# A change to a kernel

A Trainium2 kernel in raw Bass. Each change is traced through the code before it is run; then its result is given, and at the end why.

## The kernel

This version passes the check below. Parts that the changes do not touch are left out, as marked.

~~~python
from contextlib import ExitStack
import concourse.bass as bass
from concourse import mybir
F32 = mybir.dt.float32
F16 = mybir.dt.float16
I32 = mybir.dt.int32
BF16 = mybir.dt.bfloat16
ALU = mybir.AluOpType
ACT = mybir.ActivationFunctionType
AX = mybir.AxisListType
P = 128
IMAGES, SIDE = 16, 16
TOKENS = IMAGES * SIDE * SIDE
# ... lines 14 to 21 stand in the diff
FF_B = 341
CHUNKS_B = [(0, 128), (128, 128), (256, FF_B - 256)]
DOWN_B = [P, P, FF_B - 2 * P + 1]
ROW_B = P + EXPERTS_B
HEADS, HDIM, WIN = 16, 8, 64
SCALE = HDIM ** -0.5
CHUNKS_C = [(0, 4), (4, 8), (8, 20), (20, 32)]
SUM_TILES = 2
EXPERTS_D, FF_D = 8, 384
GATE_ROWS = 32
CHUNKS_D = FF_D // P
PAIRS = 2 * TOKENS
# ... lines 34 to 39 stand in the diff
COLS_D = 16
RUNS_D = 2 * TILES // COLS_D
# ... lines 42 to 47 stand in the diff
PLACE_SHIFT = 16 * HI_SHIFT
RANK_BITS = [16, 14]
STRIDES = [4 ** k for k in reversed(range(RANK_BITS[0] // 2))]
SEG = TOKENS // 4
HALF = SEG // 2
def constants():
    import numpy as np
    p = np.arange(P)
    j, e = p // EXPERTS_B, p % EXPERTS_B
    parts = {}
    parts["ident"] = np.eye(P)
    parts["same_expert"] = e[:, None] == e[None, :]
    parts["earlier_segment"] = (e[:, None] == e[None, :]) & (j[:, None] < j[None, :])
    parts["head_of_4"] = (p[:, None] // HDIM) % 4 == np.arange(4)[None, :]
    parts["half"] = (p[:, None] // WIN) == np.arange(2)[None, :]
    u = np.arange(TILES)
    parts["token_id"] = ((u // 4 + 8 * (u % 4))[None, :] * P + p[:, None]) - ID_SHIFT
    parts["same_e16"] = p[:, None] % 16 == np.arange(16)[None, :]
    parts["same_slot_hi"] = p[:, None] // 16 == np.arange(8)[None, :]
    parts["tri"] = p[:, None] <= p[None, :]
    parts["rank8"] = np.broadcast_to(EXPERTS_D - np.arange(EXPERTS_D), (P, EXPERTS_D))
# ... lines 69 to 88 left out
    at, cols, n = {}, [], 0
    for name, a in parts.items():
        at[name] = (n, n + a.shape[1])
# ... lines 92 to 111 left out
def short_pipeline(n, parts):
    for k in range(n + max(lag for _, lag in parts)):
        for fn, lag in parts:
            if 0 <= k - lag < n:
                fn(k - lag)
def metaformer(nc, const_at, x, conv_w, conv_b, w_router, router_bias, w_up, up_bias, w_down,
               qkv_w, qk_bias, v_bias, rel_bias, mask, gate_w, w1, w3, w2, const, out):
    with ExitStack() as ctx:
        def sb(name, shape, dt=F32):
            return ctx.enter_context(nc.sbuf_tensor(name, shape, dt))
        def sem(name):
            return ctx.enter_context(nc.semaphore(name))
        def dram(name, shape, dt=F32):
            return nc.dram_tensor(name, shape, dt, kind="Internal").ap()
        psum = ctx.enter_context(nc.psum_tensor("psum", [P, 8, 512], F32))
        table = dram("table", [TOKENS, ROW_B])
# ... lines 128 to 133 stand in the diff
        scratch = sb("scratch", [P, 2 * BLOCKS * PAD * PAD])
        xpad = scratch[:, :].rearrange("p (n a b) -> p n a b", n=IMAGES, a=PAD)
        cst = sb("cst", [P, const.shape[1]])
        def C(name):
            a, b = const_at[name]
            return cst[:, a:b]
        ident = C("ident")
        zeros = sb("zeros", [P, 1024])
        arena = sb("arena", [P, 3 * 2 * HEADS * WIN])
        arena_b = sb("arena_b", [P, 2 * 3 * 512])
        def shared(pool_of, offset, shape, dt=F32):
            n = 1
            for d in shape[1:]:
                n *= d
            words = n // 2 if dt in (F16, BF16) else n
            v = pool_of[:, offset:offset + words]
            if dt != F32:
                v = v.bitcast(dt)
            if len(shape) > 2:
                names = "abcdefg"[:len(shape) - 1]
                v = v.rearrange(f"p ({' '.join(names)}) -> p {' '.join(names)}",
                                **{c: d for c, d in zip(names, shape[1:])})
            return v, offset + words
        stats = sb("stats", [P, TILES, 6])
        mean = sb("mean", [P, TILES])
# ... lines 159 to 161 left out
        std = sb("std", [P, TILES])
        rstd = sb("rstd", [P, TILES])
# ... lines 164 to 170 stand in the diff
        qkb = sb("qkb", [P, 2])
        qb_scaled = sb("qb_scaled", [P, 1])
        vb_sb = sb("vb_sb", [P, P])
        rel = sb("rel", [P, 2, HEADS * WIN])
        msk = sb("msk", [P, 2, WIN])
        k_x, at = shared(arena_b, 0, [P, 2, 4, 2 * WIN])
        q_t, at = shared(arena_b, at, [P, 2, P])
        v_x = sb("v_x", [P, 2, 2, 8, 2, HDIM + 1])
        score, at = shared(arena, 0, [P, 2, HEADS * WIN])
        prob, at = shared(arena, at, [P, 2, HEADS * WIN])
        prob_t, at = shared(arena, at, [P, 2, HEADS * WIN])
# ... lines 182 to 184 left out
        gw = sb("gw", [P, GATE_ROWS])
        w13_sb = sb("w13_sb", [P, EXPERTS_D, 2, FF_D])
        w2_sb = sb("w2_sb", [P, EXPERTS_D, CHUNKS_D, P])
# ... lines 188 to 211 left out
        tile_i = sb("tile_i", [P, 2, TILES], I32)
        slot_tile = sb("slot_tile", [P, RUNS_D, COLS_D], F16)
# ... lines 214 to 220 stand in the diff
        second_code = sb("second_code", [P, TILES_D])
        code = sb("code", [P, TILES_D])
        past_mid = sb("past_mid", [P, TILES_D])
        row_shift = sb("row_shift", [P, TILES_D])
        spare = sb("spare", [P, TILES_D])
        gather_i = sb("gather_i", [P, TILES_D], I32)
        dest_i, dest_row, dest_win = (sb(n, [P, TILES_D], I32) for n in ("dest_i", "dest_row", "dest_win"))
        x_image = dram("x_image", [TOKENS, P])
        weights_image = dram("weights_image", [2 * TILES, P])
# ... lines 230 to 233 left out
        rows_d, at = shared(arena, 0, [P, ROWS_D, P])
        silu_d, at = shared(arena, at, [P, 3, FF_D])
        act_d, at = shared(arena, at, [P, 3, FF_D])
        yx_d, at = shared(arena, at, [P, OUT_D, 2, P])
        w2_t, at = shared(arena, at, [P, 4, CHUNKS_D, P])
        w13_t, _ = shared(arena_b, 0, [P, 3, 2, FF_D])
        back1 = extra
        back2 = scratch[:, 0:TILES * P].rearrange("p (t c) -> p t c", c=P)
        wr_sb = sb("wr_sb", [P, EXPERTS_B])
        br_sb = sb("br_sb", [P, EXPERTS_B])
# ... lines 244 to 248 left out
        gate_bits, at = shared(scratch, 0, [P, 2, SEG], I32)
        digit, at = shared(scratch, at, [P, 2, SEG])
        low_key, at = shared(arena_b, 0, [P, SEG])
        rank_keys = (digit[:, 0], low_key)
        is_above, at = shared(arena_b, at, [P, 2, SEG], F16)
        signs16, at = shared(arena_b, at, [P, SEG + HALF], F16)
# ... lines 255 to 270 left out
        hi16, at = shared(arena_b, 2 * SEG, [P, TILES, EXPERTS_B], F16)
        lo16, at = shared(arena_b, at, [P, TILES, EXPERTS_B], F16)
# ... lines 273 to 281 left out
        idx_w, id_row, id_win, id_col = (sb(n, [P, EXPERTS_B], I32) for n in ("idx_w", "id_row", "id_win", "id_col"))
        rows_b, _ = shared(scratch, 0, [P, 4, 4, ROW_B])
        wu_sb, at = shared(arena, 0, [P, 2, FF_B])
        wd_sb, at = shared(arena, at, [P, 2, 4, 3, P])
        bu_sb = sb("bu_sb", [P, GROUPS_B, 3])
        act_b, _ = shared(arena_b, 0, [P, 2, 3, 512])
        y_b, at = shared(arena, at, [P, 2, 4, P])
        ld_x = [sem(f"ld_x{i}") for i in range(4)]
        ld_conv = sem("ld_conv")
        ld_ident = sem("ld_ident")
        ld_w = sem("ld_w")
        dve_seq = sem("dve_seq")
        dve_n = Tally()
        s_zero = sem("s_zero")
        s_pad = sem("s_pad")
        a_sqrt, b_sqrt, c_sqrt, d_sqrt = (sem(f"{s}_sqrt") for s in "abcd")
        a_var, b_var, c_var, d_var = (sem(f"{s}_var") for s in "abcd")
        a_xn = sem("a_xn")
        a_tr = sem("a_tr")
        a_pad = sem("a_pad")
        a_conv = sem("a_conv")
# ... lines 303 to 308 stand in the diff
        b_cnt, b_sum, b_tot, b_off, b_pos, b_ptr = (sem(f"b_{s}") for s in ("cnt", "sum", "tot", "off", "pos", "ptr"))
        b_oh, b_ohmm, b_ids, b_idt, b_idx, b_int, b_key, b_digit, b_cand, b_sign, b_won, b_higher, b_nsum = (
# ... lines 311 to 315 left out
        b_gath = [sem(f"b_gath{i}") for i in range(4)]
        b_sc = [sem(f"b_sc{i}") for i in range(2)]
        b_init = sem("b_init")
# ... lines 319 to 325 stand in the diff
             "pt", "pe", "av", "o", "res", "va", "vb", "rs"))
        (d_xn, d_tr, d_xt, d_log, d_dm, d_ex, d_sel, d_pre, d_map, d_inv, d_idx) = (
            sem(f"d_{s}") for s in ("xn", "tr", "xt", "log", "dm", "ex", "sel", "pre", "map", "inv", "idx"))
# ... lines 329 to 331 left out
        c_st = sem("c_st")
        d_rows = sem("d_rows")
# ... lines 334 to 352 stand in the diff
            words = nc.values_load_multi_w_load_instructions(packed_i[0:1, :], engines=(engine,),
                                                             min_val=0, max_val=8 ** WORD_D - 1)[1]
            return lambda t: (words[t // WORD_D] >> (3 * (t % WORD_D))) & 7
        @block.sync
        def _(sp):
            for c, (first, end) in enumerate(X_LOADS):
# ... lines 359 to 372 stand in the diff
                for w in range(2):
                    at = 16 * r + 8 * w
                    sp.dma_start(y_windows[r, w], x_tok[at:at + 8]).then_inc(b_init, 16)
            sp.wait_ge(b_gate, 2)
            for j in range(4):
                sp.dma_start(tab_v[:, 8 * j:8 * j + 8, P:ROW_B], gate[:, j:TILES:4, :]).then_inc(b_gtab, 16)
# ... lines 379 to 384 stand in the diff
                sp.dma_start(wd_sb[:, b], wd_v[:, g:g + 1]).then_inc(b_w[b], 16)
            for k in range(2):
# ... lines 387 to 393 stand in the diff
                sp.dma_start(normed_v[:, 4 * n:4 * n + 4, :], extra[:, 4 * n:4 * n + 4, :]).then_inc(d_tab, 16)
            sp.wait_ge(c_res, TILES)
            x_windows = x_image.rearrange("(t line win col) k -> win line col t k", line=8, win=2, col=8)
            for w in range(2):
                for r in range(8):
                    at = WIN * w + 8 * r
                    sp.dma_start(x_windows[w, r], x_tok[at:at + 8]).then_inc(d_ximg, 16)
            sp.wait_ge(d_ximg, 16 * 16)
            sp.dma_start(x_tok[:], x_image.rearrange("(p t) c -> p t c", p=P)).then_inc(d_xback, 16)
            sp.wait_ge(d_wout, 1)
            sp.dma_start(weights_image[:, :], xn[0:2 * TILES, 0, 0, :]).then_inc(d_ximg, 16)
            sp.wait_ge(d_ximg, 16 * 17)
            sp.dma_start(weights_i[:], weights_image.rearrange("(k a) (b t) -> (a b) k t", k=2, t=TILES)).then_inc(d_xback, 16)
            results_v = results[0:PAIRS, :].rearrange("(k p t) c -> k p t c", k=2, p=P)
            for b in range(OUT_D):
                sp.wait_ge(e_st[b], 16 * len(range(b, RUN_D, OUT_D)))
            for n in range(BLOCKS):
                for k, dst in enumerate((back1, back2)):
                    sp.dma_start(dst[:, 4 * n:4 * n + 4, :],
                                 results_v[k, :, 4 * n:4 * n + 4, :]).then_inc(f_back[n], 16)
            for n in range(BLOCKS):
                sp.wait_ge(f_sum, n + 1)
                sp.dma_start(out_v[:, 4 * n:4 * n + 4, :], x_tok[:, 4 * n:4 * n + 4, :]).then_inc(done, 16)
            sp.wait_ge(done, 16 * BLOCKS)
        @block.gpsimd
        def _(pool):
            nc.gpsimd.memset(scratch[:], 0.0).then_inc(s_pad, 1)
            nc.gpsimd.memset(zeros[:], 0.0).then_inc(s_zero, 1)
            last_row = nc.gpsimd.to_reg(TOKENS - 1)
            pool.wait_ge(b_tab, 16 * BLOCKS)
# ... lines 424 to 426 left out
            def fetch(e):
                nc.gpsimd.indirect_dma_start(
                    out=rows_b[:, e // 4 % 4, e % 4, :], out_offset=None, in_=table[:, :],
                    in_offset=bass.IndirectOffsetOnAxis(ap=idx[:, e:e + 1], axis=0),
                    bounds_check=last_row, oob_is_err=True,
                ).then_inc(b_gath[e // 4 % 4], 16)
            def add_rows(e):
# ... lines 434 to 436 left out
                nc.gpsimd.indirect_dma_start(
                    out=(y_even, y_odd)[e % 2][:, :],
                    out_offset=bass.IndirectOffsetOnAxis(ap=idx_w[:, e:e + 1], axis=0),
                    in_=y_b[:, e // 4 % 2, e % 4, :], in_offset=None, bounds_check=last_row,
                    oob_is_err=True, compute_op=ALU.add,
# ... lines 442 to 446 left out
            for e in range(EXPERTS_B):
                add_rows(e)
                if e + 4 * LAG < EXPERTS_B:
# ... lines 450 to 461 stand in the diff
                nc.gpsimd.tensor_tensor(xs, xs, vb_sb[:].unsqueeze(1), ALU.add).then_inc(c_vb, 1)
            def values(t):
# ... lines 464 to 466 left out
                nc.gpsimd.tensor_tensor(
# ... lines 468 to 470 left out
                    C("half").unsqueeze(1).unsqueeze(3).to_broadcast([P, 16, 2, HDIM]), ALU.mult).then_inc(c_v, 1)
# ... lines 472 to 476 left out
            def residual(t):
                pool.wait_ge(c_o, t + 1)
                pool.wait_ge(c_vb, t + 1)
                xs = x_tok[:, t:t + 1, :]
                nc.gpsimd.tensor_tensor(xs, xs, att[:, t % 2:t % 2 + 1, :], ALU.add).then_inc(c_res, 1)
            short_pipeline(TILES, [(residual, 8), (values, 6), (minus_peak, 4), (value_bias, 1)])
            pool.wait_ge(d_tab, 16 * BLOCKS)
            pool.wait_ge(d_idx, 1)
            last_token = nc.gpsimd.to_reg(TOKENS - 1)
            last_result = nc.gpsimd.to_reg(PAIRS + TILES_D * P - 1)
            def gather(t):
                if ROWS_D <= t < ROWS_D + X_AHEAD:
                    pool.wait_ge(e_tr, t - ROWS_D + 1)
                if t >= ROWS_D + X_AHEAD:
                    pool.wait_ge(e_yp, t - ROWS_D - X_AHEAD + 1)
# ... lines 492 to 498 stand in the diff
                    out=results[:, :],
                    out_offset=bass.IndirectOffsetOnAxis(ap=dest_i[:, t:t + 1], axis=0),
                    in_=yx_d[:, t % OUT_D, 0, :], in_offset=None, bounds_check=last_result,
                    oob_is_err=True).then_inc(e_st[t % OUT_D], 16)
# ... lines 503 to 513 left out
        def _(dve):
            def stats_of(tiles):
                for t in range(tiles.start, tiles.stop):
                    ins = nc.vector.bn_stats(stats[:, t, :], x_tok[:, t, :])
# ... lines 518 to 533 left out
            def inverse_root(tiles, sqrt_done, n):
                dve.wait_ge(sqrt_done, n)
                nc.vector.reciprocal(rstd[:, tiles], std[:, tiles]).then_inc(dve_seq, 1)
                dve.wait_ge(dve_seq, dve_n.next())
# ... lines 538 to 540 left out
            def block_variance(n, var_ready, eps):
                tiles = slice(4 * n, 4 * n + 4)
                stats_of(tiles)
                variance(tiles, var_ready, eps)
            def block_norm(n, slot, sqrt_done, ready):
                inverse_root(slice(4 * n, 4 * n + 4), sqrt_done, n + 1)
                for k in range(4):
                    ins = norm(xn[:, slot, k, :], 4 * n + k)
                ins.then_inc(ready, 1)
            def variance_a(n):
                for c, (first, _) in enumerate(X_LOADS):
                    if n == first:
                        dve.wait_ge(ld_x[c], 16)
                block_variance(n, a_var, 1e-6)
            def norm_a(n):
                if n > 0:
                    dve.wait_ge(a_tr, n)
                block_norm(n, 0, a_sqrt, a_xn)
            def residual(n):
                dve.wait_ge(a_back, n + 1)
                dve.wait_ge(a_xn, n + 1)
                xs = x_tok[:, 4 * n:4 * n + 4, :]
                nc.vector.tensor_tensor(xs, psum[:, 4 + n % 2, :].rearrange("p (t c) -> p t c", c=P), xs,
                                        ALU.add).then_inc(a_res, 1)
# ... lines 565 to 576 stand in the diff
            def col_half(ap, h):
                return ap.rearrange("p (g j) -> p g j", j=4)[:, :, 2 * h:2 * h + 2]
            def minus_top(h):
                dve.wait_ge(b_logit, (h + 1) * BLOCKS // 2)
                nc.vector.tensor_tensor(of_half(gate[:], h),
                                        psum[:, 6 + h, :].rearrange("p (j g e) -> p g j e", j=2, e=EXPERTS_B),
                                        br_sb[:].unsqueeze(1).unsqueeze(1).to_broadcast([P, 8, 2, EXPERTS_B]),
# ... lines 584 to 587 left out
                nc.vector.tensor_tensor(of_half(gate[:], h), of_half(gate[:], h),
                                        col_half(top[:], h).unsqueeze(3).to_broadcast([P, 8, 2, EXPERTS_B]),
                                        ALU.subtract).then_inc(b_sub, 1)
            def over_total(h):
# ... lines 592 to 596 left out
                nc.vector.tensor_tensor(of_half(gate[:], h), of_half(gate[:], h),
                                        col_half(inv[:], h).unsqueeze(3).to_broadcast([P, 8, 2, EXPERTS_B]),
                                        ALU.mult).then_inc(b_gate, 1)
# ... lines 600 to 604 left out
            nc.vector.tensor_scalar(half_expert[:], C("same_expert"), 0.5, None, ALU.mult).then_inc(dve_seq, 1)
# ... lines 606 to 620 left out
            def rank_round(d, k):
# ... lines 622 to 634 left out
                nc.vector.scalar_tensor_tensor(cand[:], C("won")[:, 5 * c:5 * c + 5], strides_won[:, 0:1],
                                               moved[:], ALU.mult, ALU.add).then_inc(b_cand, 1)
# ... lines 637 to 640 left out
            nc.vector.tensor_scalar(above_first[:], cand[:, 0:1], -1.0, -0.5, ALU.mult, ALU.add).then_inc(b_key, 1)
            dve.wait_ge(b_digit, 2)
            nc.vector.scalar_tensor_tensor(low_key[:], digit[:, 0], cand[:, 0:1], digit[:, 1], ALU.is_equal,
                                           ALU.mult).then_inc(b_key, 1)
# ... lines 645 to 667 left out
            nc.vector.tensor_tensor_scan(n_above, zeros[:], above, 0.0, ALU.add, ALU.add).then_inc(dve_seq, 1)
            dve_n.next()
            nc.vector.tensor_tensor_scan(n_tied, zeros[:], tied, 0.0, ALU.add, ALU.add).then_inc(dve_seq, 1)
# ... lines 671 to 674 left out
            nc.vector.scalar_tensor_tensor(n_above, n_above, offs[:, 0:1], above, ALU.add, ALU.mult).then_inc(dve_seq, 1)
            dve_n.next()
            nc.vector.scalar_tensor_tensor(n_tied, n_tied, offs[:, 1:2], tied, ALU.add, ALU.mult).then_inc(dve_seq, 1)
# ... lines 678 to 684 left out
            for a in range(2):
                dve.wait_ge(b_ptr, a + 1)
                nc.vector.tensor_scalar(hi_v[:, a], psum[:, a, :], 1 / 16, -7.5 / 16, ALU.mult, ALU.add).then_inc(dve_seq, 1)
# ... lines 688 to 702 left out
            for h in range(2):
                nc.vector.tensor_tensor(picked[:, h], psum[:, 4 + h, 0:256].rearrange("p (l e) -> p l e", e=16),
                                        C("same_e16").unsqueeze(1).to_broadcast([P, 16, 16]),
                                        ALU.mult).then_inc(dve_seq, 1)
# ... lines 707 to 710 left out
            nc.vector.tensor_tensor(ids_x[:], ids_f[:].unsqueeze(2).to_broadcast([P, 2, 8, 16]),
                                    C("same_slot_hi").unsqueeze(1).unsqueeze(3).to_broadcast([P, 2, 8, 16]),
                                    ALU.mult).then_inc(b_ids, 1)
            dve.wait_ge(b_idt, 1)
            nc.vector.tensor_scalar(idx[:], psum[:, 2, 0:EXPERTS_B], float(ID_SHIFT), None, ALU.add).then_inc(b_idx, 1)
# ... lines 716 to 732 left out
            for g in range(GROUPS_B):
# ... lines 734 to 740 left out
                for k in range(4):
                    nc.vector.tensor_scalar(y_b[:, b, k, :], psum[:, 5 + b, P * k:P * (k + 1)],
                                            rows_b[:, g % 4, k, P + 4 * g + k:P + 4 * g + k + 1], None,
# ... lines 744 to 749 stand in the diff
                                        msk[:, w, :].unsqueeze(1).to_broadcast([P, HEADS, WIN]),
                                        ALU.add).then_inc(c_rel, 1)
                nc.vector.tensor_copy(v_x[:, w, :, :, :, HDIM].rearrange("p w a h -> p (w a) h"),
                                      C("half").unsqueeze(1).to_broadcast([P, 16, 2])).then_inc(c_one, 1)
            dve.wait_ge(c_rel, 3)
# ... lines 755 to 761 stand in the diff
                dve.wait_ge(c_sum, c + 1)
                stats_of(chunk(c))
                variance(chunk(c), c_var, 1e-6)
            def chunk_scale(c):
                inverse_root(chunk(c), c_sqrt, c + 1)
                nc.vector.scalar_tensor_tensor(recentre[:, chunk(c)], mean[:, chunk(c)], -1.0, rstd[:, chunk(c)],
                                               ALU.mult, ALU.mult).then_inc(c_rs, 1)
# ... lines 769 to 785 left out
            def keys(t):
# ... lines 787 to 791 left out
                nc.vector.scalar_tensor_tensor(
                    k_x[:, b], psum[:, 1, P:2 * P].unsqueeze(1).to_broadcast([P, 4, P]), qkb[:, 1:2],
                    C("head_of_4").unsqueeze(2).to_broadcast([P, 4, P]),
                    ALU.add, ALU.mult).then_inc(c_k, 1)
            def add_bias(t):
# ... lines 797 to 800 left out
                nc.vector.tensor_tensor(score[:, b, :].rearrange("p (q n) -> p q n", q=4),
                                        psum[:, 2:6, 0:4 * WIN],
                                        rel[:, b, :].rearrange("p (q n) -> p q n", q=4), ALU.add).then_inc(c_sb, 1)
# ... lines 804 to 807 left out
            def normalize(t):
# ... lines 809 to 815 left out
                nc.vector.tensor_tensor(att[:, b, :].rearrange("p (h d) -> p h d", d=HDIM), o[:, :, 0:HDIM],
                                        inv_sum[:, b, :].unsqueeze(2).to_broadcast([P, HEADS, HDIM]),
                                        ALU.mult).then_inc(c_o, 1)
            def tile_stats(t):
                dve.wait_ge(c_res, t + 1)
                nc.vector.bn_stats(stats[:, t:t + 1, :], x_tok[:, t:t + 1, :]).then_inc(c_st, 1)
# ... lines 822 to 856 left out
            def gate_rows(h):
                dve.wait_ge(d_log, (4, BLOCKS + 1)[h])
                nc.vector.tensor_copy(xn[:, h].rearrange("p k n -> p (k n)"), psum[:, (2, 5)[h], :]).then_inc(d_rows, 1)
            def gate_logits(h):
                dve.wait_ge(d_log, (BLOCKS - 1, BLOCKS + 2)[h])
# ... lines 862 to 882 left out
            nc.vector.tensor_tensor(weight2, ratio[:], weight1, ALU.mult).then_inc(d_wt, 1)
# ... lines 884 to 908 left out
            for r in range(RUNS_D):
# ... lines 910 to 917 left out
                nc.vector.tensor_tensor(oh_token[:, r], oh_tile, token_h[:, run:run + 1, :].to_broadcast(of_tile),
                                        ALU.mult).then_inc(d_col, 1)
            link(nc.vector.tensor_scalar(past[:], end_tile[:, 0:EXPERTS_D - 1], C("partition"), None, ALU.is_le, ALU.add,
                                         accum_out=tile_e[:]))
            nc.vector.tensor_scalar(tile_digit[:], C("word_digit"), tile_e[:, 0:1], None, ALU.mult).then_inc(d_digit, 1)
# ... lines 923 to 926 left out
            nc.vector.tensor_scalar(gather_i[:], past_mid[:], -1.0, float(MIDDLE), ALU.mult, ALU.add).then_inc(d_idx, 1)
# ... lines 928 to 940 left out
            nc.vector.tensor_copy(xn[0:2 * TILES, 0, 0, :], psum[0:2 * TILES, 7, 0:P]).then_inc(d_wout, 1)
            dve.wait_ge(d_wout, 1)
            def product(t):
# ... lines 944 to 948 left out
                nc.vector.tensor_tensor(act_d[:, b, :], silu_d[:, b, :], psum[:, 4 + b, 0:FF_D],
                                        ALU.mult).then_inc(e_act, 1)
# ... lines 951 to 953 left out
            for n in range(BLOCKS):
# ... lines 955 to 960 left out
                tiles = slice(4 * n, 4 * n + 4)
# ... lines 962 to 964 left out
        def _(act):
            act.dma_start(ident, const[:, 0:P]).then_inc(ld_ident, 16)
            for dst, src in CONV_LOADS:
                act.dma_start(dst, src).then_inc(ld_conv, 16)
            def chunk_root(c):
                act.wait_ge(c_var, c + 1)
                tiles = slice(*CHUNKS_C[c])
                nc.scalar.activation(std[:, tiles], var_eps[:, tiles], ACT.Sqrt).then_inc(c_sqrt, 1)
# ... lines 973 to 975 left out
            def block_root(n, var_ready, sqrt_done):
                act.wait_ge(var_ready, n + 1)
                nc.scalar.activation(std[:, 4 * n:4 * n + 4], var_eps[:, 4 * n:4 * n + 4],
                                     ACT.Sqrt).then_inc(sqrt_done, 1)
            def pad(n):
# ... lines 981 to 983 left out
                nc.scalar.copy(xpad[:, 2 * n:2 * n + 2, 1:SIDE + 1, 1:SIDE + 1],
                               psum[:, 0, :].rearrange("p (n a c) -> p n a c", n=2, a=SIDE)).then_inc(a_pad, 1)
            def relu(n):
                if n == 0:
                    act.wait_ge(ld_conv, 16 * len(CONV_LOADS))
                act.wait_ge(a_conv, n + 1)
                if n > 1:
                    act.wait_ge(a_back, n - 1)
                nc.scalar.activation(conv_t[:, n % 2, :], psum[:, 2 + n % 2, :], ACT.Relu,
                                     bias=conv_bs[:, 0:1]).then_inc(a_relu, 1)
            def evac_b(n):
                act.wait_ge(b_tr, n + 1)
# ... lines 996 to 1003 stand in the diff
                gate_h = gate_v[:, :, 2 * h:2 * h + 2, :]
                nc.scalar.activation(gate_h, gate_h, ACT.Exp).then_inc(b_exp, 1)
            for d in range(2):
                act.wait_ge(b_int, d + 1)
                nc.scalar.activation(digit[:, d], gate_bits[:, d], ACT.Copy, bias=1.0).then_inc(b_digit, 1)
            with nc.allow_low_precision(reason="sums of at most 1024 signs are whole numbers that fp16 holds"):
                def rank_round(d, k):
                    act.wait_ge(b_cand, RANK_BITS[0] // 2 * d + k + d + 1)
                    nc.scalar.activation(signs16[:, SEG:], rank_keys[d][:, HALF:SEG], ACT.Sign, bias=cand[:, 4:5],
                                         accum_out=sign_sum[:, 0:1]).then_inc(b_sign, 1)
                    nc.scalar.activation(signs16[:, 0:SEG], rank_keys[d], ACT.Sign, bias=cand[:, 3:4],
# ... lines 1015 to 1019 left out
                nc.scalar.activation(signs16[:, 0:SEG], digit[:, 0], ACT.Sign, bias=above_first[:, 0:1],
# ... lines 1021 to 1025 left out
            with act.Fori(0, TILES // 4) as i:
                for k in range(4):
# ... lines 1028 to 1030 left out
                    nc.scalar.activation(oh_id[:, b].rearrange("p h a e -> p (h a e)"),
                                         oh_hi[:, b].rearrange("p h a e -> p (h a e)"), ACT.Copy,
                                         scale=cst[:, bass.ds(token0 + u, 1)]).then_inc(b_ohid, 1)
            nc.scalar.activation(total[:, 0:1], inv[:, 0:1], ACT.Silu)
            act.wait_ge(b_one, 1)
            for g in range(GROUPS_B):
                for c, (_, n) in enumerate(CHUNKS_B):
                    act.wait_ge(b_up, 3 * g + c + 1)
                    if g > 1:
                        act.wait_ge(b_down, g - 1)
                    nc.scalar.activation(act_b[0:n, g % 2, c, :], psum[0:n, 2 + c, :], ACT.Silu,
                                         bias=bu_sb[0:n, g, c:c + 1]).then_inc(b_act, 1)
# ... lines 1043 to 1048 stand in the diff
                        act.wait_ge(c_rs, c + 1)
                if t > 1:
                    act.wait_ge(c_tr, t - 1)
                nc.scalar.activation(xn[:, t % 2, 0, :], x_tok[:, t, :], ACT.Identity, bias=recentre[:, t:t + 1],
                                     scale=rstd[:, t:t + 1]).then_inc(c_xn, 1)
# ... lines 1054 to 1058 left out
            def evac_query_value(t):
# ... lines 1060 to 1062 left out
                nc.scalar.activation(q_t[:, t % 2, :], psum[:, 1, 0:P], ACT.Identity, bias=qb_scaled[:, 0:1],
                                     scale=SCALE).then_inc(c_q, 1)
# ... lines 1065 to 1146 left out
            for n in range(BLOCKS):
                act.wait_ge(f_back[n], 16 * 2)
                for t in range(4 * n, 4 * n + 4):
                    ins = nc.scalar.activation(back2[:, t, :], back2[:, t, :], ACT.Copy, scale=weights_i[:, 1, t:t + 1])
                ins.then_inc(f_scaled, 1)
        @block.tensor
        def _(pe):
            def transpose(dst, src):
                return nc.tensor.transpose(dst, src, ident)
            def transpose_a(n):
                pe.wait_ge(a_xn, n + 1)
                if n == 0:
                    pe.wait_ge(ld_ident, 16)
                if n > 0:
                    pe.wait_ge(a_pad, n)
# ... lines 1162 to 1184 stand in the diff
                    pe.wait_ge(a_res, n - 1)
                for k in range(4):
                    ins = transpose(psum[:, 4 + n % 2, P * k:P * (k + 1)], conv_t[:, n % 2, P * k:P * (k + 1)])
                ins.then_inc(a_back, 1)
            def transpose_b(n):
                pe.wait_ge(b_xn, n + 1)
                if n > 0:
                    pe.wait_ge(b_xt, n)
                for k in range(4):
                    ins = transpose(psum[:, 1, P * k:P * (k + 1)], xn[:, 1, k, :])
                ins.then_inc(b_tr, 1)
            def route(n):
                if n == 0:
                    pe.wait_ge(ld_w, 16 * len(LOADS))
                pe.wait_ge(b_xt, n + 1)
                for k in range(4):
                    t = 4 * n + k
# ... lines 1202 to 1209 stand in the diff
                                gate[:, 4 * g:4 * g + 4, :].rearrange("p j e -> p (j e)"))
                if g % 4 == 3:
# ... lines 1212 to 1256 left out
            def group_rows(g):
                pe.wait_ge(b_gath[g % 4], 64 * (g // 4) + 64)
# ... lines 1259 to 1288 left out
            def products(t):
# ... lines 1290 to 1296 left out
                for w in range(2):
                    for h in range(2):
                        o = psum[WIN * h:WIN * h + WIN, 1, 2 * P + WIN * w:2 * P + WIN * (w + 1)]
                        cols = slice(2 * P + WIN * h, 2 * P + WIN * (h + 1))
                        ins = nc.tensor.matmul(o, xt[:, b, WIN * w:WIN * (w + 1)], wqkv[:, cols], start=True, stop=True)
                ins.then_inc(c_qkv, 1)
            def transpose_normed(t):
# ... lines 1304 to 1308 left out
                transpose(psum[:, 0, 0:P], xn[:, t % 2, 0, :]).then_inc(c_tr, 1)
# ... lines 1310 to 1322 left out
            def transpose_prob(t):
                pe.wait_ge(c_exp, t + 1)
                for h in range(2):
                    if t > 0:
                        pe.wait_ge(c_pe, 2 * t + h - 1)
                    for k in range(4):
                        at = 512 * h + P * k
                        ins = transpose(psum[:, 6 + h, P * k:P * (k + 1)], prob[:, t % 2, at:at + P])
                    ins.then_inc(c_pt, 1)
            def weigh_values(t):
# ... lines 1333 to 1338 left out
                for pair in range(8):
                    for w in range(2):
                        n = 2 * (HDIM + 1)
                        ins = nc.tensor.matmul(psum[WIN * w:WIN * (w + 1), 0, P + n * pair:P + n * (pair + 1)],
                                               prob_t[:, b, P * pair + WIN * w:P * pair + WIN * (w + 1)],
# ... lines 1344 to 1349 stand in the diff
                if n < BLOCKS:
                    pe.wait_ge(d_xn, n + 1)
# ... lines 1352 to 1355 left out
                if n > 0:
                    m = n - 1
                    pe.wait_ge(d_xt, 2 + n)
                    rows = slice(GATE_ROWS * (m % 4), GATE_ROWS * (m % 4 + 1))
                    nc.tensor.matmul(psum[rows, (2, 5)[m // 4], :], gw[:], xt[:, m % 2, :], start=True,
                                     stop=True).then_inc(d_log, 1)
            def gate_back(h):
                pe.wait_ge(d_rows, h + 1)
                for k in range(4):
                    ins = transpose(psum[:, 6 + h, P * k:P * (k + 1)], xn[:, h, k, :])
# ... lines 1366 to 1369 left out
            short_pipeline(TILES, [(products, 2), (transpose_normed, 1), (transpose_prob, 6), (scores, 3),
                                   (weigh_values, 7), (early_gate, 7)])
            for n in range(2, BLOCKS + 1):
                gate_block(n)
                if n == BLOCKS - 2:
# ... lines 1375 to 1383 left out
            for r in range(RUNS_D):
                k, first_run = r * 2 // RUNS_D, r % (RUNS_D // 2) == 0
                pe.wait_ge(d_col, r + 1)
                for c in range(COLS_D):
                    ins = nc.tensor.matmul(psum[:, 4, TILES_D * k:TILES_D * (k + 1)], oh_lane[:, r, :, c],
                                           oh_token[:, r, :, c], start=first_run and c == 0,
                                           stop=not first_run and c == COLS_D - 1)
            ins.then_inc(d_inv, 1)
            pe.wait_ge(d_digit, 1)
            nc.tensor.matmul(psum[:, 5, 0:WORDS_D], ones_b[:], tile_digit[:], start=True, stop=True).then_inc(d_word, 1)
# ... lines 1394 to 1400 stand in the diff
                    pe.wait_ge(e_xt, t - 1)
                if t >= X_AHEAD + 2:
                    pe.wait_ge(e_y, t - X_AHEAD - 1)
                ins = transpose(psum[:, 7 * (t % 2), P:2 * P], rows_d[:, t % ROWS_D, :])
# ... lines 1405 to 1445 left out
_IN_NAMES = ["x", "conv_w", "conv_b", "w_router", "b_router", "w_up", "b_up", "w_down",
             "qkv_w", "qk_bias", "v_bias", "rel_bias", "mask", "gate_w", "w1", "w3", "w2", "const"]
def lay_out(inputs):
    import numpy as np
# ... lines 1450 to 1459 stand in the diff
    down = np.zeros((EXPERTS_B, 3 * P, P), up.dtype)
    down[:, :FF_B] = a["L0_ffn_W_down"]
    down[:, FF_B] = a["L0_ffn_b_down"]
    w0 = np.stack(np.meshgrid(np.arange(8), np.arange(8), indexing="ij")).reshape(2, -1)
    rel = w0[:, :, None] - w0[:, None, :] + 7
    rel = rel[0] * 15 + rel[1]
    bias = a["L1_conv_bias_table"][rel].transpose(0, 2, 1)
    qb = a["L1_conv_qkv_b"]
    w2 = a["L1_ffn_w2"]
    gate_w = a["L1_ffn_gate_w"]
    gate_pad = np.zeros((P, GATE_ROWS), gate_w.dtype)
    gate_pad[:, :EXPERTS_D] = gate_w.T
    v_cols = np.arange(P).reshape(HEADS // 2, 2, HDIM).transpose(1, 0, 2).ravel()
# ... lines 1473 to 1479 stand in the diff
        "w_up": up.transpose(1, 0, 2),
        "b_up": b_up.reshape(GROUPS_B, 3, P).transpose(2, 0, 1),
        "w_down": down.reshape(EXPERTS_B, 3, P, P).transpose(2, 0, 1, 3).reshape(P, -1),
        "qkv_w": a["L1_conv_qkv_w"].T[:, qkv_cols],
        "qk_bias": qb[:2 * P].reshape(2, P).T,
        "v_bias": qb[2 * P:].reshape(1, P),
        "rel_bias": np.concatenate([bias, bias]).reshape(P, HEADS * WIN),
        "mask": window_mask(),
        "gate_w": gate_pad,
        "w1": a["L1_ffn_w1"].transpose(2, 0, 1),
        "w3": a["L1_ffn_w3"].transpose(2, 0, 1),
        "w2": w2.transpose(2, 0, 1).reshape(CHUNKS_D, P, EXPERTS_D, P).transpose(1, 2, 0, 3),
# ... lines 1492 to 1509 left out
~~~

## The check

Each version is built for the chip and then run in the instruction-level simulator with its race detector on. The run must end, and the outputs must be finite and agree with the reference within bounds. A version can fail by a data race, a semaphore race, a deadlock, NaN or inf, wrong values, a read of memory that it has not written, or a refusal by the build. The simulator fills memory that was never written with NaN and refuses most reads of bytes that still belong to an earlier tile.

## Change 1, to the kernel above

~~~diff
--- before.py
+++ after.py
@@ -14,8 +14,9 @@
 TILES = TOKENS // P
 BLOCKS = TILES // 4
 PAD = SIDE + 2
-TAPS = 9
-FIRST_TAPS = 5
+TAP_ROWS, TAP_COLS = 3, 3
+QUARTER = P // 4
+TAP_PARTS = TAP_COLS * QUARTER
 X_LOADS = [(0, 1), (1, 3), (3, 5), (5, BLOCKS)]
 EXPERTS_B, GROUPS_B = 32, 8
 CAP = TOKENS // EXPERTS_B
@@ -34,6 +35,8 @@
 WORD_D = 8
 EARLY_D = 6
 NORMS_HIDDEN = 3
+IMAGE = PAD * PAD
+SHIFTED = 2 * IMAGE - (TAP_COLS - 1)
 TILES_D = PAIRS // P + EXPERTS_D
 WORDS_D = TILES_D // WORD_D
 MIDDLE = TOKENS // 2
@@ -42,6 +45,7 @@
 RUN_D = TILES_D - 1
 ROWS_D = 6
 OUT_D = 6
+ROWS_IN_B = [16 * EXPERTS_B // 4] * 4 + [0] * (ROWS_D - 4)
 X_AHEAD = 4
 ID_SHIFT = 2048
 HI_SHIFT = 1536
@@ -128,6 +132,7 @@
         y_even = dram("y_even", [TOKENS, P])
         y_odd = dram("y_odd", [TOKENS, P])
         normed = dram("normed", [TOKENS, P])
+        padded = dram("padded", [P, IMAGES * IMAGE])
         results = dram("results", [PAIRS + TILES_D * P, P])
         x_tok = sb("x_tok", [P, TILES, P])
         extra = sb("extra", [P, TILES, P])
@@ -164,7 +169,9 @@
         recentre = sb("recentre", [P, TILES])
         xn = sb("xn", [P, 2, 4, P])
         xt = sb("xt", [P, 2, 512])
-        conv_sb = sb("conv_sb", [P, TAPS, P])
+        conv_sb = sb("conv_sb", [P, TAP_ROWS, 4, QUARTER])
+        shifted = [shared(pool_of, at, [P, 4, 2 * IMAGE])[0] for pool_of, at in
+                   ((arena, 0), (arena, 8 * IMAGE), (arena_b, 0))]
         conv_bs = sb("conv_bs", [P, 1])
         conv_t = sb("conv_t", [P, 2, 512])
         wqkv = sb("wqkv", [P, 3 * P])
@@ -214,7 +221,7 @@
         slot_lane = sb("slot_lane", [P, RUNS_D, COLS_D], F16)
         token_h = sb("token_h", [P, RUNS_D // 2, COLS_D], F16)
         lane_h, _ = shared(conv_t[:].rearrange("p k n -> p (k n)"), 0, [P, P, COLS_D], F16)
-        tile_no_h, _ = shared(conv_sb[:].rearrange("p k n -> p (k n)"), 0, [P, TILES_D, COLS_D], F16)
+        tile_no_h = sb("tile_no_h", [P, TILES_D, COLS_D], F16)[:]
         oh_lane, at = shared(scratch, 0, [P, RUNS_D, P, COLS_D], F16)
         oh_tile, _ = shared(scratch, at, [P, TILES_D, COLS_D], F16)
         oh_token, _ = shared(arena, 0, [P, RUNS_D, TILES_D, COLS_D], F16)
@@ -303,6 +310,9 @@
         a_relu = sem("a_relu")
         a_back = sem("a_back")
         a_res = sem("a_res")
+        b_rs = sem("b_rs")
+        a_out = sem("a_out")
+        a_in = [sem(f"a_in{i}") for i in range(3)]
         b_xn, b_tr, b_xt, b_logit = (sem(f"b_{s}") for s in ("xn", "tr", "xt", "logit"))
         b_tab = sem("b_tab")
         b_sub, b_exp, b_gate, b_gtab, b_gtr = (sem(f"b_{s}") for s in ("sub", "exp", "gate", "gtab", "gtr"))
@@ -319,7 +329,6 @@
         b_one = sem("b_one")
         b_ohhi, b_ohid = sem("b_ohhi"), sem("b_ohid")
         done = sem("done")
-        c_ld = [sem(f"c_ld{i}") for i in range(4)]
         (c_sum, c_rel, c_one, c_xn, c_tr, c_xt, c_qkv, c_q, c_k, c_v, c_s, c_sb, c_mx, c_sub, c_exp, c_pt,
          c_pe, c_av, c_o, c_res, c_va, c_vb, c_rs) = (sem(f"c_{s}") for s in (
              "sum", "rel", "one", "xn", "tr", "xt", "qkv", "q", "k", "v", "s", "sb", "mx", "sub", "exp",
@@ -334,19 +343,21 @@
         f_scaled = sem("f_scaled")
         e_tr, e_xt, e_h1, e_h3, e_silu, e_act, e_yp, e_y, e_w, d_wout = (
             sem(f"e_{s}") for s in ("tr", "xt", "h1", "h3", "silu", "act", "yp", "y", "w", "wout"))
-        e_ld = [sem(f"e_ld{i}") for i in range(ROWS_D)]
+        rows_in = b_gath + [sem(f"rows_in{i}") for i in range(4, ROWS_D)]
         e_st = [sem(f"e_st{i}") for i in range(OUT_D)]
         f_back = [sem(f"f_back{i}") for i in range(BLOCKS)]
         f_sum = sem("f_sum")
         x_v = x.rearrange("p (t c) -> p t c", c=P)
         out_v = out.rearrange("(p t) c -> p t c", p=P)
         block = ctx.enter_context(nc.Block())
-        CONV_LOADS = [(conv_sb[:], conv_w.rearrange("p (t c) -> p t c", t=TAPS)), (conv_bs[:], conv_b)]
-        LOADS = [(cst[:, P:], const[:, P:]), (wr_sb[:], w_router), (br_sb[:], router_bias.partition_broadcast(P)),
-                 (bu_sb[:], up_bias),
-                 (wqkv[:], qkv_w), (qkb[:], qk_bias), (vb_sb[:], v_bias.partition_broadcast(P)), (rel[:, 0, :], rel_bias),
-                 (rel[:, 1, :], rel_bias), (msk[:], mask.rearrange("h p j -> p h j")), (gw[:], gate_w),
-                 (w13_sb[:, :, 0, :], w1), (w13_sb[:, :, 1, :], w3), (w2_sb[:], w2)]
+        CONV_LOADS = [(conv_sb[0:TAP_PARTS], conv_w.rearrange("p (t q c) -> p t q c", t=TAP_ROWS, q=4)),
+                      (conv_bs[:], conv_b)]
+        LOADS = [(wr_sb[:], w_router), (br_sb[:], router_bias.partition_broadcast(P)), (bu_sb[:], up_bias),
+                 (cst[:, P:], const[:, P:])]
+        LATE_LOADS = [(wqkv[:], qkv_w), (qkb[:], qk_bias), (vb_sb[:], v_bias.partition_broadcast(P)),
+                      (rel[:, 0, :], rel_bias), (rel[:, 1, :], rel_bias), (msk[:], mask.rearrange("h p j -> p h j")),
+                      (gw[:], gate_w), (w13_sb[:, :, 0, :], w1), (w13_sb[:, :, 1, :], w3), (w2_sb[:], w2)]
+        ALL_LOADED = 16 * (len(LOADS) + len(LATE_LOADS))
         def by_partition(rows):
             return rows.rearrange("(p t) c -> p t c", p=P)
         def tile_experts(engine):
@@ -359,14 +370,27 @@
                 sp.dma_start(x_tok[:, 4 * first:4 * end, :], x_v[:, 4 * first:4 * end, :]).then_inc(ld_x[c], 16)
             for dst, src in LOADS:
                 sp.dma_start(dst, src).then_inc(ld_w, 16)
+            def spread_block(n):
+                cols = slice(2 * IMAGE * n, 2 * IMAGE * (n + 1))
+                sp.wait_ge(a_pad, n + 1)
+                sp.dma_start(padded[:, cols], scratch[:, cols]).then_inc(a_out, 16)
+                sp.wait_ge(a_out, 16 * (n + 1))
+                if n > 2:
+                    sp.wait_ge(a_conv, n - 2)
+                by_quarter = padded.rearrange("(q p) f -> p q f", q=4)
+                for dx in range(TAP_COLS):
+                    at = 2 * IMAGE * n + dx
+                    sp.dma_start(shifted[n % 3][QUARTER * dx:QUARTER * (dx + 1), :, 0:SHIFTED],
+                                 by_quarter[:, :, at:at + SHIFTED]).then_inc(a_in[n % 3], 16)
+            tab_v = table.rearrange("(t p) c -> p t c", p=P)
+            def table_block(n):
+                sp.wait_ge(b_xn, n + 1)
+                sp.dma_start(tab_v[:, 4 * n:4 * n + 4, 0:P], xn[:, 1]).then_inc(b_tab, 16)
+            short_pipeline(BLOCKS, [(table_block, 6), (spread_block, 0)])
             sp.wait_ge(s_zero, 1)
             for c in range(4):
                 sp.dma_start(y_odd.rearrange("(p line) c -> p (line c)", p=P)[:, 1024 * c:1024 * (c + 1)],
                              zeros[:]).then_inc(b_init, 16)
-            tab_v = table.rearrange("(t p) c -> p t c", p=P)
-            for n in range(BLOCKS):
-                sp.wait_ge(b_xn, n + 1)
-                sp.dma_start(tab_v[:, 4 * n:4 * n + 4, 0:P], xn[:, 1]).then_inc(b_tab, 16)
             sp.wait_ge(a_res, BLOCKS)
             y_windows = y_even.rearrange("(win line col t) k -> line win col t k", win=2, line=8, col=8)
             for r in range(8):
@@ -379,6 +403,9 @@
             wd_v = w_down.rearrange("p (g e k c) -> p g e k c", g=GROUPS_B, e=4, k=3)
             for g in range(GROUPS_B):
                 b = g % 2
+                if g == 2:
+                    for dst, src in LATE_LOADS:
+                        sp.dma_start(dst, src).then_inc(ld_w, 16)
                 if g > 1:
                     sp.wait_ge(b_down, g - 1)
                 sp.dma_start(wu_sb[:, b, :], w_up[:, g:g + 1, :]).then_inc(b_w[b], 16)
@@ -387,7 +414,7 @@
                 sp.wait_ge(b_sc[k], 16 * 16)
             for c, (a, b) in enumerate(CHUNKS_C):
                 for src, dst in ((y_even, x_tok), (y_odd, extra)):
-                    sp.dma_start(dst[:, a:b], by_partition(src)[:, a:b]).then_inc(c_ld[c], 16)
+                    sp.dma_start(dst[:, a:b], by_partition(src)[:, a:b]).then_inc(ld_x[c], 16)
             normed_v = normed.rearrange("(t p) c -> p t c", p=P)
             for n in range(BLOCKS):
                 sp.wait_ge(d_xn, n + 1)
@@ -450,12 +477,13 @@
                     fetch(e + 4 * LAG)
             for c in range(2, len(CHUNKS_C)):
                 first, end = CHUNKS_C[c]
-                pool.wait_ge(c_ld[c], 16 * 2)
+                pool.wait_ge(ld_x[c], 16 * 3)
                 pool.wait_ge(c_sum, c)
                 for t in range(first, end, SUM_TILES):
                     tiles = slice(t, t + SUM_TILES)
                     ins = nc.gpsimd.tensor_tensor(x_tok[:, tiles, :], x_tok[:, tiles, :], extra[:, tiles, :], ALU.add)
                 ins.then_inc(c_sum, 1)
+            pool.wait_ge(ld_w, ALL_LOADED)
             def value_bias(t):
                 pool.wait_ge(c_xn, t + 1)
                 xs = x_tok[:, t:t + 1, :]
@@ -492,7 +520,7 @@
                 nc.gpsimd.indirect_dma_start(
                     out=rows_d[:, t % ROWS_D, :], out_offset=None, in_=normed[:, :],
                     in_offset=bass.IndirectOffsetOnAxis(ap=gather_i[:, t:t + 1], axis=0),
-                    bounds_check=last_token, oob_is_err=True).then_inc(e_ld[t % ROWS_D], 16)
+                    bounds_check=last_token, oob_is_err=True).then_inc(rows_in[t % ROWS_D], 16)
             def scatter(t):
                 pool.wait_ge(e_y, t + 1)
                 nc.gpsimd.indirect_dma_start(
@@ -565,12 +593,12 @@
             def variance_b(n):
                 dve.wait_ge(a_res, n + 1)
                 block_variance(n, b_var, 1e-5)
-            def norm_b(n):
-                if n > 0:
-                    dve.wait_ge(b_tr, n)
-                    dve.wait_ge(b_tab, 16 * n)
-                block_norm(n, 1, b_sqrt, b_xn)
-            short_pipeline(BLOCKS, [(variance_a, 0), (norm_a, 0), (norm_b, 4), (residual, 3), (variance_b, 3)])
+            def scale_b(n):
+                tiles = slice(4 * n, 4 * n + 4)
+                inverse_root(tiles, b_sqrt, n + 1)
+                nc.vector.scalar_tensor_tensor(recentre[:, tiles], mean[:, tiles], -1.0, rstd[:, tiles], ALU.mult,
+                                               ALU.mult).then_inc(b_rs, 1)
+            short_pipeline(BLOCKS, [(variance_a, 0), (residual, 5), (variance_b, 5), (norm_a, 0), (scale_b, 5)])
             dve.wait_ge(ld_w, 16 * len(LOADS))
             def of_half(ap, h):
                 return ap.rearrange("p (g j) e -> p g j e", j=4)[:, :, 2 * h:2 * h + 2, :]
@@ -744,6 +772,7 @@
                                             ALU.mult).then_inc(b_y, 1)
             def heads(ap):
                 return ap.rearrange("p (h j) -> p h j", j=WIN)
+            dve.wait_ge(ld_w, ALL_LOADED)
             nc.vector.tensor_scalar(qb_scaled[:], qkb[:, 0:1], SCALE, None, ALU.mult).then_inc(c_rel, 1)
             for w in range(2):
                 nc.vector.tensor_tensor(heads(rel[:, w, :]), heads(rel[:, w, :]),
@@ -755,7 +784,7 @@
             def chunk(c):
                 return slice(*CHUNKS_C[c])
             def chunk_sum(c):
-                dve.wait_ge(c_ld[c], 16 * 2)
+                dve.wait_ge(ld_x[c], 16 * 3)
                 nc.vector.tensor_tensor(x_tok[:, chunk(c), :], x_tok[:, chunk(c), :], extra[:, chunk(c), :],
                                         ALU.add).then_inc(c_sum, 1)
             def chunk_variance(c):
@@ -996,8 +1025,18 @@
                 if n > 1:
                     act.wait_ge(b_logit, n - 1)
                 nc.scalar.copy(xt[:, n % 2, :], psum[:, 1, :]).then_inc(b_xt, 1)
-            short_pipeline(BLOCKS, [(lambda n: block_root(n, a_var, a_sqrt), 0), (pad, 0), (relu, 2),
-                                    (lambda n: block_root(n, b_var, b_sqrt), 4), (evac_b, 5)])
+            def norm_b(n):
+                act.wait_ge(b_rs, n + 1)
+                if n > 0:
+                    act.wait_ge(b_tr, n)
+                    act.wait_ge(b_tab, 16 * n)
+                for t in range(4 * n, 4 * n + 4):
+                    ins = nc.scalar.activation(xn[:, 1, t % 4, :], x_tok[:, t, :], ACT.Identity, bias=recentre[:, t:t + 1],
+                                               scale=rstd[:, t:t + 1])
+                ins.then_inc(b_xn, 1)
+            short_pipeline(BLOCKS, [(lambda n: block_root(n, a_var, a_sqrt), 0),
+                                    (lambda n: block_root(n, b_var, b_sqrt), 5), (relu, 3), (pad, 0), (norm_b, 5),
+                                    (evac_b, 6)])
             gate_v = gate[:].rearrange("p (g j) e -> p g j e", j=4)
             for h in range(2):
                 act.wait_ge(b_sub, h + 1)
@@ -1043,6 +1082,7 @@
             nc.scalar.activation(total[:, 1:2], inv[:, 0:1], ACT.Sqrt)
             chunk_root(0)
             act.wait_ge(c_rel, 1)
+            act.wait_ge(ld_w, ALL_LOADED)
             def norm_tile(t):
                 for c, (first, _) in enumerate(CHUNKS_C):
                     if t == first:
@@ -1162,23 +1202,19 @@
                 for k in range(4):
                     ins = transpose(psum[:, 0, P * k:P * (k + 1)], xn[:, 0, k, :])
                 ins.then_inc(a_tr, 1)
-            def taps(n, which):
-                for tap in which:
-                    dy, dx = tap // 3, tap % 3
-                    ins = nc.tensor.matmul(psum[:, 2 + n % 2, :], conv_sb[:, tap, :],
-                                           xpad[:, 2 * n:2 * n + 2, dy:dy + SIDE, dx:dx + SIDE],
-                                           start=tap == 0, stop=tap == TAPS - 1)
-                return ins
             def convolve(n):
                 if n == 0:
                     pe.wait_ge(ld_conv, 16 * len(CONV_LOADS))
-                pe.wait_ge(a_pad, n + 1)
+                pe.wait_ge(a_in[n % 3], 16 * TAP_COLS * (n // 3 + 1))
                 if n > 1:
                     pe.wait_ge(a_relu, n - 1)
-                taps(n, range(FIRST_TAPS))
-                if n + 1 < BLOCKS:
-                    transpose_a(n + 1)
-                taps(n, range(FIRST_TAPS, TAPS)).then_inc(a_conv, 1)
+                for dy in range(TAP_ROWS):
+                    for q in range(4):
+                        pixels = shifted[n % 3][0:TAP_PARTS, q, :].rearrange("p (i a b) -> p i a b", i=2, a=PAD)
+                        ins = nc.tensor.matmul(psum[QUARTER * q:QUARTER * (q + 1), 2 + n % 2, :],
+                                               conv_sb[0:TAP_PARTS, dy, q, :], pixels[:, :, dy:dy + SIDE, 0:SIDE],
+                                               start=dy == 0, stop=dy == TAP_ROWS - 1)
+                ins.then_inc(a_conv, 1)
             def transpose_back(n):
                 pe.wait_ge(a_relu, n + 1)
                 if n > 1:
@@ -1202,8 +1238,7 @@
                     ins = nc.tensor.matmul(psum[:, 6 + t // 16, EXPERTS_B * (t % 16):EXPERTS_B * (t % 16 + 1)],
                                            xt[:, n % 2, P * k:P * (k + 1)], wr_sb[:], start=True, stop=True)
                 ins.then_inc(b_logit, 1)
-            transpose_a(0)
-            short_pipeline(BLOCKS, [(transpose_b, 4), (convolve, 0), (transpose_back, 1), (route, 5)])
+            short_pipeline(BLOCKS, [(convolve, 3), (transpose_back, 4), (transpose_a, 0), (transpose_b, 6), (route, 7)])
             pe.wait_ge(b_gate, 2)
             for g in range(8):
                 ins = transpose(psum[:, g // 4, P * (g % 4):P * (g % 4 + 1)],
@@ -1344,6 +1379,7 @@
                                                v_x[:, b, w, pair].rearrange("p h d -> p (h d)"), start=True, stop=True)
                 ins.then_inc(c_av, 1)
             pe.wait_ge(c_one, 2)
+            pe.wait_ge(ld_w, ALL_LOADED)
             def gate_block(n):
                 if n == 0:
                     pe.wait_ge(c_sb, TILES)
@@ -1394,7 +1430,7 @@
             pe.wait_ge(d_map, 1)
             pe.wait_ge(d_idx, 2)
             def rows_t(t):
-                pe.wait_ge(e_ld[t % ROWS_D], 16 * (t // ROWS_D + 1))
+                pe.wait_ge(rows_in[t % ROWS_D], ROWS_IN_B[t % ROWS_D] + 16 * (t // ROWS_D + 1))
                 if t == 1:
                     pe.wait_ge(d_wout, 1)
                 if 2 <= t < X_AHEAD + 2:
@@ -1450,10 +1486,11 @@
     a = {k: np.asarray(v) for k, v in inputs.items()}
     k = a["L0_conv_kernel"]
     width = k.shape[2]
-    conv = np.zeros((P, TAPS, P), k.dtype)
-    for g in range(P // width):
-        s = slice(g * width, (g + 1) * width)
-        conv[s, :, s] = k.reshape(TAPS, width, P)[:, :, s].transpose(1, 0, 2)
+    conv = np.zeros((TAP_COLS, QUARTER, TAP_ROWS, 4, QUARTER), k.dtype)
+    for co in range(P):
+        q, o = divmod(co, QUARTER)
+        i = o // width * width
+        conv[:, i:i + width, :, q, o] = k[:, :, :, co].transpose(1, 2, 0)
     up = a["L0_ffn_W_up"]
     b_up = np.zeros((GROUPS_B, 3 * P), up.dtype)
     b_up[:, :FF_B] = a["L0_ffn_b_up"]
@@ -1473,7 +1510,7 @@
     qkv_cols = np.concatenate([np.arange(2 * P), 2 * P + v_cols])
     return {
         "x": a["x"].reshape(TILES, P, P).transpose(1, 0, 2).reshape(P, -1),
-        "conv_w": conv.reshape(P, TAPS * P),
+        "conv_w": conv.reshape(TAP_PARTS, TAP_ROWS * P),
         "conv_b": a["L0_conv_bias"].reshape(P, 1),
         "w_router": a["L0_ffn_W_router"],
         "b_router": a["L0_ffn_b_router"],
~~~

### Trace

1. Hunks in order.
 - Constants: `TAP_ROWS`, `QUARTER` = 32, `TAP_PARTS` = 96, `IMAGE` = 324, `SHIFTED` = 646, and `ROWS_IN_B` for six rows.
 - Buffers: DRAM `padded`; `conv_sb` [P,3,4,32]; three `shifted` views in `arena`/`arena_b`; `tile_no_h` gets its own SBUF tensor.
 - Semaphores: `b_rs`, `a_out` and `a_in[3]` added; `c_ld` merged into `ld_x`; `e_ld` merged into `rows_in = b_gath + ...`.
 - Loads: `LOADS` split, with `LATE_LOADS` issued at `g == 2`; `ALL_LOADED` waits on DVE, Pool, ACT and PE.
 - SP: `spread_block` and `table_block` in one pipeline; the `y_odd` zeroing moves after it.
 - DVE/ACT: `norm_b` moves to ACT, DVE keeps `scale_b`, lags change.
 - PE: `convolve` becomes 12 matmuls on banks 2/3; order changes.
 - Host: `conv` layout.

2. Space and extents. One `shifted` view is 4*648 = 2592 words. `arena` has 3*2*16*64 = 6144 and the second view ends at 5184. `arena_b` has 3072. `conv_sb` falls from 4608 to 1536 bytes per partition and `tile_no_h` adds 72*16*2 = 2304, so SBUF shrinks by 768 bytes. Semaphores: -4, -6+2, +5, net -3.

3. Does a matmul read past what the DMA wrote? The DMA writes columns 0:646 of each 648. `pixels[:, :, dy:dy + SIDE, 0:SIDE]` reaches at most i=1, a=17, b=15: 324+306+15 = 645. That is the last written word. Partitions written are 32*dx to 32*dx+31 for dx 0..2, i.e. 0..95, and exactly 0:96 are read. The source for n=7, dx=2 ends at 4536+2+646 = 5184, the width of `padded`. No unwritten byte is read.

4. Is the convolution the same sum? `shifted[32*dx+i, q, f]` holds channel 32q+i at flat pixel f+dx. The host gives `conv[dx, i, dy, q, o] = k[dy, dx, i_local, co]`: the slice (dy, dx, width) transposed by (1,2,0) is (dx, width, dy), matching the left side. `i = o // width * width` is the group's start inside the quarter, valid when width divides 32; the value of width is not printed. The reshape (96, 3*128) matches `p (t q c)`.

5. PSUM accumulation. Loop order is dy outer, q inner, so four groups are open in one bank at once. Does one `start` clear another? The Trainium skill's PSUM page limits the clear to the bank times the 32-partition quadrants written. Each group writes partitions 32q..32q+31, exactly one quadrant, so they are independent. Start partitions 0/32/64/96 are legal column tiles; `gate_block` has the same output shape with K=128. Stationary [96,32], moving 96 by 512, output 512 fp32: one bank.

6. The spread chain. SP waits `a_pad` n+1, writes `padded`, waits `a_out` 16*(n+1), then issues three reads. Does the DRAM read see landed data? The full count is waited with a single DMA pending on `a_out`, which the skill's DMA page requires. Border zeros come from the Pool memset; ACT's wait on it lies among the omitted `pad` lines, unchanged, and `a_pad` carries it on.

7. `a_in[n % 3]`: three DMAs give 48. n=0 waits 48, n=3 waits 96, n=6 waits 144. Could block 3's DMAs meet block 0's wait? Spread 3 waits `a_conv` 1, after convolve 0 completed. The same wait orders the overwrite of `shifted[0]` after its last read. n=7 waits `a_conv` 5, i.e. convolve 4, same slot. Closed.

8. Deadlock, step k on each queue.
 - DVE: variance_a(k), residual(k-5), variance_b(k-5), norm_a(k), scale_b(k-5).
 - ACT: root a(k), root b(k-5), relu(k-3), pad(k), norm_b(k-5), evac_b(k-6).
 - PE: convolve(k-3), back(k-4), transpose_a(k), transpose_b(k-6), route(k-7).
 - SP: table(k-6), spread(k).

 At k=7: residual(2) needs back(2), PE step 6. norm_a(7) needs root a(7), ACT's first item. Convolve(4) needs spread(4) (SP step 4) and relu(2) (ACT step 5). relu(4) needs convolve(4), first on PE, and back(2). back(3) needs relu(3) from ACT step 6 and residual(1) from DVE step 6. transpose_a(7) needs norm_a(7) and pad(6). pad(7) follows it. norm_b(2) needs `b_rs` 3 from scale_b(2), `b_tr` 2 from transpose_b(1) (PE step 7, whose input norm_b(1) was ACT step 6), and `b_tab` 32 from table(1), SP's first item, needing `b_xn` 2. Spread(7) needs pad(7) and convolve(4). evac_b(1) needs transpose_b(1). No item needs a later one.

 At k=0 only variance_a, root a, norm_a, transpose_a, pad and spread run, in dependency order. The tail (table to k=13, route to k=14) only drops items. No cycle.

9. PSUM banks in the pipeline. Bank 0: transpose_a waits `a_pad`. Bank 1: transpose_b waits `b_xt`. Banks 2/3: convolve waits `a_relu` n-1. Banks 4/5: back waits `a_res` n-1. Banks 6/7 are read after `b_logit`. No unordered pair.

10. ACT `norm_b`. It writes `xn[:, 1]`. Its readers are transpose_b(n-1) and table DMA n-1, covered by `b_tr` n and `b_tab` 16n. `recentre` is carried by `b_rs`; `rstd` is waited through `dve_seq` before the DVE op that increments `b_rs`. `x_tok` was written by residual, covered through `b_var`. The increment sits on the fourth activation, and the PSUM page calls ScalarE's queue strict FIFO. `variance_b(n)` overwrites block n's statistics: residual waited `a_back` and `a_xn` for that block first.

11. Does the later use of `arena`, `arena_b` or `scratch` collide with convolve or the new DMAs? SP loads `wu_sb` only after `a_res` 8, which follows every convolve. DVE uses of `scratch`/`arena_b` come after routing, which follows all residuals. The DMA reads of `scratch` ended at `a_out`, before the `a_in` DMAs that convolve waited for.

12. `ld_w`: 4 + 10 loads, total 224 = `ALL_LOADED`. Could late increments meet the wait for 64? SP issues late loads after `b_gate` 2; DVE's wait for 64 and PE's in route(0) both precede that. Any wait in omitted lines is not judged. Consumers of `wqkv`, `rel`, `vb_sb`, `gw`: DVE, Pool and PE each wait 224 first, as does ACT. SP reaches `g == 2` without needing those engines' later work.

13. `ld_x[c]`: 16 from input loads, then 32, waited as 48; the old wait for 16 was passed long before the reload. `rows_in`: 32 fetches over four semaphores give 8*16 = 128 each, equal to `16 * EXPERTS_B // 4`; the extra two start at 0. PE waits 128 + 16 for t=0, and 16 for t=4. The last `group_rows` wait is 128, met before `d_idx` lets a gather issue.

14. `tile_no_h`: its writer is in omitted lines, under the same name, and losing an alias removes only a hazard.

15. Weighing: the riskiest new access is the overwrite of `shifted[n % 3]`, closed by `sp.wait_ge(a_conv, n - 2)`, with the read closed by `pe.wait_ge(a_in[n % 3], 16 * TAP_COLS * (n // 3 + 1))`. No fault was found in the printed lines; the remaining doubt is in omitted waits on `ld_w` and the kernel width. The forecast is a pass.

Verdict before the run: it passes the check (chance of passing: 84 in 100).

### Result

The version failed with a data race.

~~~text
RaceCondition: Single-core race (core 0)
READ(zeros) without proper synchronization with prior op WRITE(zeros) which is Pool instruction #6, but this READ is only synchronized with Pool instructions through #5.
Prior Instruction I-279 :  PL Memset out=[dt.float32@zeros_set:[[1024, 128], [1, 1024]]] mode=Const constant=0  update:S[s_zero]++1
Current Instruction I-1582 : DVE TensorScalarPtr wait:S[b_tot]>=2 out=[dt.float32@scratch_set+2048:[[5184, 128], [1, 1024]]] in=[dt.float32@zeros_set:[[1024, 128], [1, 1024]], 0, dt.float32@scratch_set:[[5184, 128], [1, 1024]]] op0=AluOpType.add reverse0=False op1=AluOpType.add reverse1=False apply_transpose=False is_tensor_scalar_addr=False is_scalar_tensor_tensor=True is_tensor_tensor_scan=True negate_second_output=False  update:S[dve_seq]++1
~~~

## Trying a fix

The message names Pool #6, the memset of `zeros` that raises `s_zero`, and a DVE scan, I-1582, whose inputs include `zeros`. The scan waits `b_tot` >= 2, and DVE is ordered only through Pool #5, most likely the `scratch` memset. Before the change SP waited `s_zero` ahead of the table DMAs, and DVE's `norm_b` waited `b_tab`, so DVE inherited the memset. The change places `sp.wait_ge(s_zero, 1)` after `short_pipeline`, behind every table DMA, and moves the `b_tab` wait to ACT. No printed wait now carries #6 to DVE before the scans. DVE needs `s_zero` itself before both scans on `zeros`. Waiting beside the `ld_w` wait covers both without relying on SP's issue order; SP already waits before its own reads.

~~~diff
--- before.py
+++ after.py
@@ -601,4 +601,5 @@
             short_pipeline(BLOCKS, [(variance_a, 0), (residual, 5), (variance_b, 5), (norm_a, 0), (scale_b, 5)])
             dve.wait_ge(ld_w, 16 * len(LOADS))
+            dve.wait_ge(s_zero, 1)
             def of_half(ap, h):
                 return ap.rearrange("p (g j) e -> p g j e", j=4)[:, :, 2 * h:2 * h + 2, :]
~~~

`s_zero` is raised once, by the memset itself, so a DVE wait for 1 orders both scans after the write. Pool issues that memset at its head with no printed wait before it, so no cycle appears, and no count or space changes. The remaining risk is a second fault hidden behind this one, such as an omitted reader that leaned on the old `ld_w` or `b_tab` waits. The printed lines show none, so a pass is likelier. Chance of passing: 80 in 100.

The patched version passed the check.

The pass confirms that the added `s_zero` wait cured the race here; the patched version was not run on a chip. It orders both scans after the memset, giving up DVE's freedom to start `minus_top` before the memset ends. "DVE needs `s_zero` itself" is too strong: `sp.wait_ge(s_zero, 1)` ahead of `short_pipeline` would also order them, through `a_in`, `convolve` and `b_logit`, but would hold back the DMAs.

## Why change 1 failed

The Trainium skill's architecture page says engines synchronise only through semaphores, so the order is missing on a chip too. Whether the early memset would ever be late enough to harm a run is not settled (not run). Moving `norm_b` to ACT alone need not have cut the inherited order, because DVE later waits `b_logit`, which follows ACT's work; hoisting the table DMAs emptied `b_tab` of it.

The trace in hindsight. No step visited `zeros`. Step 1 recorded "the `y_odd` zeroing moves after it" but passed over the `s_zero` wait that moved with it. Step 10 treated `b_tab` only as protection for `xn[:, 1]`, and step 11 asked about `arena`, `arena_b` and `scratch` but left out `zeros`, the other buffer that Pool's opening memsets fill. It was assumed that a wait moved with its block carried only the order its own buffer needs.

The printed lines were enough to raise the question, though only the run rules out a covering wait in the left-out DVE lines: `zeros` has one printed writer, the scans read it as `zeros[:]`, and the only printed wait on `s_zero` before the patch is SP's. Asking which DVE wait followed SP's wait would have led to `b_tab` and then to the hoisted `table_block`.

The counts in steps 2, 3, 7, 12 and 13 hold on a recount. Step 15 put the remaining doubt in `ld_w` waits and the kernel width; neither was the fault, and the patched version passed with both unchanged.

To carry over. When a change hoists DMAs above a wait on their issuing queue, or moves a wait to another engine, list every buffer whose order was inherited through that semaphore, not only the one the DMA touches, and find a surviving path for each later access that needs that order.
